# A change to a kernel

A Trainium2 kernel in Tile for eight cores. Each change is traced through the code before it is run; then its result is given, and at the end why.

## The inputs

From the reference program:

~~~python
kernel_name = 'mk_adj_preln_d1_adj_r2_1a02b4'
_drawn_inputs = setup_float32
def setup_float32(seed: int=0):
    np.random.seed(seed)
    _w = jnp.asarray
    def _rec_inputs():
        import jax
        import jax.numpy as jnp
        _gk = jax.random.key(0)
        x = -0.0002928 + 1 * jax.random.normal(jax.random.fold_in(_gk, 1), (16, 512, 256), jnp.float32)
        _a = jax.random.bernoulli(jax.random.fold_in(_gk, 2), 0.03125, (512, 512))
        _a = jnp.logical_or(_a, jnp.swapaxes(_a, -1, -2))
        _a = jnp.logical_or(_a, jnp.eye(512, dtype=bool))
        _af = _a.astype(jnp.float32)
        adj = _af
        return (x, adj)
    x, adj = _rec_inputs()
    def _L0_gnn_setup():
        import jax, jax.numpy as jnp
        import numpy as np
        B, N, D, H = (4, 1024, 256, 8)
        HD = D // H
        key = jax.random.key(0)
        ks = jax.random.split(key, 10)
        x = jax.random.normal(ks[0], (B, N, D), dtype=jnp.float32)
        adj = (jax.random.uniform(ks[1], (N, N)) < 0.1).astype(jnp.float32)
        s = 1.0 / np.sqrt(D)
        Wq = jax.random.normal(ks[2], (D, D), dtype=jnp.float32) * s
        Wk = jax.random.normal(ks[3], (D, D), dtype=jnp.float32) * s
        Wv = jax.random.normal(ks[4], (D, D), dtype=jnp.float32) * s
        Wo = jax.random.normal(ks[5], (D, D), dtype=jnp.float32) * s
        bq = jnp.zeros((D,), jnp.float32)
        bk = jnp.zeros((D,), jnp.float32)
        bv = jnp.zeros((D,), jnp.float32)
        bo = jnp.zeros((D,), jnp.float32)
        return {'x': x, 'adj': adj, 'Wq': Wq, 'bq': bq, 'Wk': Wk, 'bk': bk, 'Wv': Wv, 'bv': bv, 'Wo': Wo, 'bo': bo}
    _L0_gnn_all = _L0_gnn_setup()
    _L0_gnn_in = {k: v for k, v in _L0_gnn_all.items() if k in ('Wq', 'bq', 'Wk', 'bk', 'Wv', 'bv', 'Wo', 'bo')}
    del _L0_gnn_all
    return {'x': x, 'adj': adj, 'L0_gnn_Wq': _L0_gnn_in['Wq'], 'L0_gnn_bq': _L0_gnn_in['bq'], 'L0_gnn_Wk': _L0_gnn_in['Wk'], 'L0_gnn_bk': _L0_gnn_in['bk'], 'L0_gnn_Wv': _L0_gnn_in['Wv'], 'L0_gnn_bv': _L0_gnn_in['bv'], 'L0_gnn_Wo': _L0_gnn_in['Wo'], 'L0_gnn_bo': _L0_gnn_in['bo']}
def setup_float32(seed=0):
    import zlib
    import numpy as np
    out = dict(_drawn_inputs(seed))
    spreads = {'L0_gnn_bq': (0.0, 0.8),
     'L0_gnn_bk': (0.0, 0.8),
     'L0_gnn_bv': (0.0, 0.1),
     'L0_gnn_bo': (0.0, 0.1)}
    factors = {}
    for name, (base, spread) in spreads.items():
        noise = np.random.default_rng([zlib.crc32(name.encode()), seed]).standard_normal(out[name].shape)
        drawn = base * np.exp(spread * noise) if base else spread * noise
        out[name] = jnp.asarray(drawn.astype(out[name].dtype))
    for name, factor in factors.items():
        out[name] = (out[name] * factor).astype(out[name].dtype)
    return out
def setup_inputs():
    return {k: jnp.asarray(v).astype(jnp.bfloat16) for k, v in setup_float32(0).items()}
~~~

## The kernel

This version passes the check below.

~~~python
import math
from collections import defaultdict
from contextlib import ExitStack
import concourse.bass as bass
import concourse.tile as tile
from concourse import masks, mybir
from concourse.libnrt import (
    PhysicalAddress,
    get_dma_mask_from_physical,
    logical_to_physical_core_id,
)
BF16 = mybir.dt.bfloat16
F32 = mybir.dt.float32
ACT = mybir.ActivationFunctionType
ALU = mybir.AluOpType
ENG = mybir.EngineType
NB, N, D, H, HD = 2, 512, 256, 8, 32
SCALE = 1.0 / math.sqrt(HD)
EPS = 1e-5
CHUNKS = [(0, 0, 2), (0, 2, 2), (1, 0, 2), (1, 2, 1), (1, 3, 1)]
POOL_MASKS = {1, 3, 8, 11}
PE_MASKS = {5, 7, 10, 13, 31, 30}
def input_shard_spec():
    return {"x": (("core_a", "core_b", "hbm"), None, None)}
def bcast(ap, axis, n):
    shape = list(ap.shape)
    return ap.unsqueeze(axis).broadcast_to([*shape[:axis], n, *shape[axis:]])
def root_of(arm):
    phys = logical_to_physical_core_id(arm.logical - arm.logical % 8, arm.node_id_4)
    return phys, PhysicalAddress.from_phys(phys, node_id=arm.node_id_4)
def kernel(tc: tile.TileContext, ins: dict, outs: list) -> None:
    nc = tc.nc
    x, adj = ins["x"], ins["adj"]
    out = outs[0]
    with (
        tc.sbuf_pool(name="const", bufs=1) as cp,
        tc.sbuf_pool(name="work", bufs=1) as wp,
        tc.psum_pool(name="ps", bufs=3) as ps,
        tc.psum_pool(name="acc", bufs=1) as pacc,
        ExitStack() as order,
    ):
        order.enter_context(tc.manual_schedule(engines={ENG.PE, ENG.Activation, ENG.DVE, ENG.Pool}))
        nc.scalar.preload_act_table_set("natural_log_exp_and_others")
        xs = cp.tile([128, NB, 4, D], BF16, name="xs")
        w = {}
        for k in ("q", "k", "v", "o"):
            w[k] = cp.tile([128, 2, D], BF16, name="w" + k)
        brow = cp.tile([6, 128], BF16, name="brow")
        bob = cp.tile([128, D], BF16, name="bob")
        adjs = cp.tile([128, 4, N], BF16, name="adjs")
        xv = x[:, :, :].rearrange("b (p t) f -> b p t f", t=4)
        av_ = adj[:, :].rearrange("(p t) k -> p t k", t=4)
        def load_w(eng, k):
            eng.dma_start(out=w[k][:], in_=ins["L0_gnn_W" + k][:, :].rearrange("(c p) e -> p c e", p=128))
        def load_b(eng, i, k):
            eng.dma_start(out=brow[2 * i : 2 * i + 2, :], in_=ins["L0_gnn_b" + k][:].rearrange("(c p) -> c p", p=128))
        nc.sync.dma_start(out=xs[:, 0, 0:2], in_=xv[0, :, 0:2])
        nc.sync.dma_start(out=xs[:, 0, 2:4], in_=xv[0, :, 2:4])
        load_w(nc.sync, "q")
        load_w(nc.sync, "k")
        for i, k in enumerate(("q", "k", "v")):
            load_b(nc.sync, i, k)
        nc.sync.dma_start(out=adjs[:, 0:2], in_=av_[:, 0:2])
        load_w(nc.sync, "v")
        nc.sync.dma_start(out=xs[:, 1], in_=xv[1])
        nc.sync.dma_start(out=adjs[:, 2:4], in_=av_[:, 2:4])
        load_w(nc.sync, "o")
        nc.sync.dma_start(out=bob[:], in_=ins["L0_gnn_bo"][:].unsqueeze(0).broadcast_to([128, D]))
        junk = cp.tile([128, N], BF16, name="junk")
        nc.vector.memset(junk[:], 0.0)
        epst = cp.tile([128, 1], F32, name="epst")
        nc.vector.memset(epst[:], EPS)
        ident = cp.tile([128, 128], BF16, name="ident")
        masks.make_identity(nc, ident[:])
        ones = cp.tile([128, 32], BF16, name="ones")
        nc.vector.memset(ones[:], 1.0)
        qT = cp.tile([128, 2, NB, N], BF16, name="qT")
        kT = cp.tile([128, 2, NB, N], BF16, name="kT")
        vv = cp.tile([128, NB, 4, D], BF16, name="vv")
        adjT = cp.tile([128, 4, N], BF16, name="adjT")
        negT = cp.tile([128, 4, N], BF16, name="negT")
        hT = cp.tile([128, NB, 2, N], BF16, name="hT")
        h = cp.tile([128, NB, 4, D], BF16, name="h")
        st = cp.tile([128, NB, 4, 6], F32, name="st")
        mv = cp.tile([128, NB, 4, 2], F32, name="mv")
        rstd = cp.tile([128, NB, 4], F32, name="rstd")
        bcol = cp.tile([128, 6], F32, name="bcol")
        bvc = cp.tile([128, 2], BF16, name="bvc")
        bo2 = cp.tile([128, D], F32, name="bo2")
        xb = cp.tile([128, NB, 4, D], F32, name="xb")
        recv = cp.tile([128, 8, NB * 4, D], BF16, name="recv")
        yall = cp.tile([128, NB * 4, D], BF16, name="yall")
        def slot(name, shape, dt=F32):
            return ps.tile(shape, dt, tag="s", name=name)
        def ln_stats(b, t):
            nc.vector.bn_stats(out=st[:, b, t, :], in_=xs[:, b, t, :])
            nc.vector.bn_aggr(out=mv[:, b, t, :], in_=st[:, b, t, :])
        def ln_rstd(b, t0, n):
            r = rstd[:, b, t0 : t0 + n]
            nc.scalar.activation(out=r, in_=mv[:, b, t0 : t0 + n, 1], func=ACT.Ln, bias=epst[:], scale=1.0)
            nc.scalar.activation(out=r, in_=r, func=ACT.Exp, scale=-0.5)
        def ln_apply(eng, b, t):
            eng.tensor_scalar(
                out=h[:, b, t, :], in0=xs[:, b, t, :], scalar1=mv[:, b, t, 0:1], scalar2=rstd[:, b, t : t + 1],
                op0=ALU.subtract, op1=ALU.mult,
            )
        def h_transpose(b, g):
            pt = slot("pt", [128, 2, 256], BF16)
            for i in range(2):
                for c in range(2):
                    nc.tensor.transpose(
                        pt[:, c, i * 128 : (i + 1) * 128], h[:, b, 2 * g + i, c * 128 : (c + 1) * 128], ident[:]
                    )
            return pt
        def hsl(b, g):
            return hT[:, b, :, g * 256 : (g + 1) * 256]
        def proj(b, g, which):
            p = slot("pqk", [128, len(which), 2, 256])
            for i, k in enumerate(which):
                for t in range(2):
                    for c in range(2):
                        nc.tensor.matmul(
                            p[:, i, t, :], w[k][:, c, t * 128 : (t + 1) * 128], hT[:, b, c, g * 256 : (g + 1) * 256],
                            start=c == 0, stop=c == 1,
                        )
            return p
        def evac(eng, b, g, k, t, p):
            dst = (qT if k == "q" else kT)[:, t, b, g * 256 : (g + 1) * 256]
            col = bcol[:, (0 if k == "q" else 2) + t : (1 if k == "q" else 3) + t]
            if eng is nc.scalar:
                nc.scalar.activation(out=dst, in_=p, func=ACT.Identity, bias=col)
            else:
                nc.vector.tensor_scalar_add(dst, p, col)
        def v_proj(b, g):
            p = slot("pv", [128, 2, D])
            for i in range(2):
                t = 2 * g + i
                for c in range(2):
                    nc.tensor.matmul(
                        p[:, i, :], hT[:, b, c, t * 128 : (t + 1) * 128], w["v"][:, c, :], start=c == 0, stop=c == 1
                    )
            nc.vector.tensor_copy(vv[:, b, 2 * g : 2 * g + 2], p[:])
        def adj_transpose(g, kts):
            p = slot("pa", [128, len(kts), 256], BF16)
            for i, kt in enumerate(kts):
                for j in range(2):
                    nc.tensor.transpose(p[:, i, j * 128 : (j + 1) * 128], adjs[:, 2 * g + j, kt::4], ident[:])
            sl = (slice(None), slice(kts[0], kts[-1] + 1), slice(g * 256, (g + 1) * 256))
            nc.vector.tensor_copy(adjT[sl], p[:])
        def neg_mask(eng, kt, g):
            sl = (slice(None), kt, slice(g * 256, (g + 1) * 256))
            eng.tensor_scalar(
                out=negT[sl], in0=adjT[sl], scalar1=-1.0, scalar2=1e9, op0=ALU.add, op1=ALU.mult
            )
        slots = []
        first, last = {}, {}
        for c, (b, t0, nt) in enumerate(CHUNKS):
            first[c] = len(slots)
            nk = 2 // nt
            slots += [(c, (k0, nk), jp) for k0 in range(0, 4, nk) for jp in range(2)]
            last[c] = len(slots) - 1
        S, P, ACC = {}, {}, {}
        done = defaultdict(int)
        def geometry(i):
            c, (k0, nk), jp = slots[i]
            b, t0, nt = CHUNKS[c]
            return c, b, k0, nk, jp, t0 * 128, nt * 128
        def scores(i):
            c, b, k0, nk, jp, q0, qn = geometry(i)
            s = slot("s", [128, 2, 2, nk, qn])
            pem = i in PE_MASKS
            if pem:
                for a in range(2):
                    nc.tensor.matmul(
                        s[:, a], ident[:], bcast(negT[:, k0 : k0 + nk, q0 : q0 + qn], 1, 2),
                        start=True, stop=False, skip_group_check=True,
                    )
            for e in range(nk):
                for t in range(2):
                    for a in range(2):
                        j = 2 * jp + a
                        nc.tensor.matmul(
                            s[:, a, t, e, :],
                            kT[32 * j : 32 * j + 32, t, b, (k0 + e) * 128 : (k0 + e + 1) * 128],
                            qT[32 * j : 32 * j + 32, t, b, q0 : q0 + qn],
                            start=not pem, stop=True, skip_group_check=pem,
                        )
            S[i] = s
        def exps(i):
            c, b, k0, nk, jp, q0, qn = geometry(i)
            p = wp.tile([128, 2, 2, nk, qn], BF16, tag="p", bufs=8, name="p")
            nc.scalar.activation(out=p[:], in_=S.pop(i)[:], func=ACT.Exp, scale=SCALE)
            P[i] = p
        def mask(i):
            if i in PE_MASKS:
                return
            c, b, k0, nk, jp, q0, qn = geometry(i)
            eng = nc.gpsimd if i in POOL_MASKS else nc.vector
            pv = P[i][:].rearrange("k a t e q -> k (a t) e q")
            eng.tensor_tensor(out=pv, in0=pv, in1=bcast(adjT[:, k0 : k0 + nk, q0 : q0 + qn], 1, 4), op=ALU.mult)
        def attend(i):
            c, b, k0, nk, jp, q0, qn = geometry(i)
            if c not in ACC:
                ACC[c] = (pacc.tile([128, 2, qn], F32, tag="av", name="av"), pacc.tile([128, 2, qn], F32, tag="sm", name="sm"))
            av, sm = ACC[c]
            p = P.pop(i)
            for e in range(nk):
                for t in range(2):
                    for a in range(2):
                        j = 2 * jp + a
                        done[c, j, "v"] += 1
                        nc.tensor.matmul(
                            av[32 * j : 32 * j + 32, t, :],
                            vv[:, b, k0 + e, (4 * t + j) * 32 : (4 * t + j) * 32 + 32],
                            p[:, a, t, e, :],
                            start=done[c, j, "v"] == 1, stop=done[c, j, "v"] >= 7, skip_group_check=True,
                        )
                for a in range(2):
                    j = 2 * jp + a
                    done[c, j, "s"] += 1
                    nc.tensor.matmul(
                        sm[32 * j : 32 * j + 32, :, :], ones[:], p[:, a, :, e, :],
                        start=done[c, j, "s"] == 1, stop=done[c, j, "s"] == 4,
                    )
        AT = {}
        def normalize(c):
            qn = CHUNKS[c][2] * 128
            av, sm = ACC[c]
            rs = wp.tile([128, 2, qn], F32, tag="rs", bufs=2, name="rs")
            nc.scalar.activation(out=rs[:], in_=sm[:], func=ACT.Ln)
            nc.scalar.activation(out=rs[:], in_=rs[:], func=ACT.Exp, scale=-1.0)
            at = wp.tile([128, 2, qn], BF16, tag="at", bufs=2, name="at")
            nc.vector.tensor_tensor(out=at[:], in0=av[:], in1=rs[:], op=ALU.mult)
            AT[c] = at
        def project_out(c):
            b, t0, nt = CHUNKS[c]
            at = AT[c]
            yp = slot("yp", [128, nt, D])
            for i in range(nt):
                for t in range(2):
                    nc.tensor.matmul(
                        yp[:, i, :], at[:, t, i * 128 : (i + 1) * 128], w["o"][:, t, :], start=t == 0, stop=t == 1
                    )
            nc.vector.tensor_tensor(
                out=yall[:, 4 * b + t0 : 4 * b + t0 + nt], in0=yp[:], in1=xb[:, b, t0 : t0 + nt, :], op=ALU.add
            )
        def residual_bias():
            pbo = slot("pbo", [128, D])
            for c in range(2):
                nc.tensor.matmul(
                    pbo[:], bvc[:, c : c + 1].broadcast_to([128, 128]), w["o"][:, c, :], start=c == 0, stop=c == 1
                )
            nc.vector.tensor_tensor(out=bo2[:], in0=pbo[:], in1=bob[:], op=ALU.add)
        def residual(b, g):
            nc.gpsimd.tensor_tensor(
                out=xb[:, b, 2 * g : 2 * g + 2], in0=xs[:, b, 2 * g : 2 * g + 2], in1=bcast(bo2[:], 1, 2), op=ALU.add
            )
        warm = slot("warm", [128, 2, N])
        for i in range(8):
            nc.tensor.matmul(warm[:, 0, :], junk[:, :128], junk[:], start=True, stop=True)
        ln_stats(0, 0)
        ln_stats(0, 1)
        ln_rstd(0, 0, 2)
        ln_stats(0, 2)
        ln_apply(nc.vector, 0, 0)
        ln_apply(nc.vector, 0, 1)
        ln_stats(0, 3)
        ln_rstd(0, 2, 2)
        pt0 = h_transpose(0, 0)
        nc.scalar.activation(out=hsl(0, 0)[:, 0], in_=pt0[:, 0], func=ACT.Relu)
        nc.vector.tensor_scalar_max(hsl(0, 0)[:, 1], pt0[:, 1], 0.0)
        ln_apply(nc.vector, 0, 2)
        ln_apply(nc.vector, 0, 3)
        pb = slot("pb", [128, 6], BF16)
        nc.tensor.transpose(pb[:], brow[:], ident[:6, :6])
        nc.vector.tensor_copy(bcol[:], pb[:])
        p0 = proj(0, 0, "qk")
        for t in range(2):
            evac(nc.scalar, 0, 0, "q", t, p0[:, 0, t])
            evac(nc.vector, 0, 0, "k", t, p0[:, 1, t])
        pt1 = h_transpose(0, 1)
        nc.vector.tensor_scalar_max(hsl(0, 1), pt1[:], 0.0)
        scores(0)
        adj_transpose(0, [0, 1])
        scores(1)
        side = defaultdict(list)
        def at_step(i, fn, *args):
            side[i].append((fn, args))
        def k_half1():
            p = proj(0, 1, "k")
            for t in range(2):
                evac(nc.vector, 0, 1, "k", t, p[:, 0, t])
        def q_half1():
            p = proj(0, 1, "q")
            for t in range(2):
                evac(nc.vector, 0, 1, "q", t, p[:, 0, t])
        def h1(g):
            pt = h_transpose(1, g)
            nc.vector.tensor_scalar_max(hsl(1, g), pt[:], 0.0)
        def proj1(g, k):
            p = proj(1, g, k)
            for t in range(2):
                evac(nc.vector, 1, g, k, t, p[:, 0, t])
        at_step(0, k_half1)
        at_step(0, v_proj, 0, 0)
        at_step(1, v_proj, 0, 1)
        at_step(1, adj_transpose, 0, [2, 3])
        at_step(2, neg_mask, nc.vector, 2, 0)
        at_step(2, neg_mask, nc.vector, 3, 0)
        at_step(4, q_half1)
        at_step(4, adj_transpose, 1, [0, 1])
        at_step(5, adj_transpose, 1, [2, 3])
        at_step(6, nc.vector.tensor_copy, bvc[:], bcol[:, 4:6])
        at_step(6, residual_bias)
        at_step(6, neg_mask, nc.vector, 1, 1)
        at_step(6, residual, 0, 0)
        at_step(6, residual, 0, 1)
        at_step(7, ln_stats, 1, 0)
        at_step(7, ln_stats, 1, 1)
        at_step(8, neg_mask, nc.vector, 2, 1)
        at_step(8, ln_stats, 1, 2)
        at_step(8, ln_stats, 1, 3)
        at_step(8, ln_rstd, 1, 0, 4)
        for t in range(4):
            at_step(9, ln_apply, nc.gpsimd, 1, t)
        at_step(11, h1, 0)
        at_step(12, h1, 1)
        at_step(12, proj1, 0, "q")
        at_step(12, proj1, 0, "k")
        at_step(13, proj1, 1, "k")
        at_step(13, v_proj, 1, 0)
        at_step(14, neg_mask, nc.gpsimd, 3, 1)
        at_step(14, v_proj, 1, 1)
        at_step(17, proj1, 1, "q")
        at_step(15, residual, 1, 0)
        at_step(15, residual, 1, 1)
        n = len(slots)
        due = defaultdict(list)
        for i, (c, kt, jp) in enumerate(slots):
            lag = 3 if i in POOL_MASKS else 1
            when = i + lag
            if c:
                when = max(when, first[c] + (3 if CHUNKS[c][2] == 2 else 2))
            due[when].append(i)
        norm_at = {last[c] + 2: c for c in range(len(CHUNKS))}
        out_at = {last[c] + 3: c for c in range(len(CHUNKS))}
        for i in range(n + 4):
            if i + 2 < n:
                scores(i + 2)
            if i < n:
                exps(i)
            if i in norm_at:
                normalize(norm_at[i])
            if i < n:
                mask(i)
            for k in due[i]:
                attend(k)
            if i in out_at:
                project_out(out_at[i])
            for fn, args in side[i]:
                fn(*args)
        order.close()
        ov = out[:, :, :].rearrange("(r b) (p t) f -> p r b t f", b=NB, t=4)
        with tc.collective(
            replica_groups=[list(range(8))], shared_outs=[recv[:]], sems=len(CHUNKS)
        ) as cc:
            for arm in tc.SwitchCoreId([ENG.Pool, ENG.SP]):
                rank = arm.logical % 8
                rphys, rpa = root_of(arm)
                if rank:
                    em = get_dma_mask_from_physical(int(arm) % 128, rphys)
                    for c, (b, t0, nt) in enumerate(CHUNKS):
                        u = 4 * b + t0
                        cc.remote_dma(
                            recv[:, rank, u : u + nt, :].rearrange("p t f -> p (t f)"),
                            yall[:, u : u + nt, :].rearrange("p t f -> p (t f)"),
                            remote_sem=cc.sems[c], pid=rpa.pnc, routing_id=rpa.rid, dma_engine_mask=em,
                        )
                else:
                    cc.wait_entry_barrier(synchronizes=[recv[:]])
                    base = arm.logical
                    total = sum(
                        bin(get_dma_mask_from_physical(logical_to_physical_core_id(base + r, arm.node_id_4), rphys)).count("1")
                        for r in range(1, 8)
                    )
                    for c, (b, t0, nt) in enumerate(CHUNKS):
                        u = 4 * b + t0
                        nc.sync.dma_start(out=ov[:, 0, b, t0 : t0 + nt, :], in_=yall[:, u : u + nt, :])
                        cc.wait_inc(cc.sems[c], total, acquire=[recv[:, :, u : u + nt, :]])
                        nc.sync.dma_start(out=ov[:, 1:8, b, t0 : t0 + nt, :], in_=recv[:, 1:8, u : u + nt, :])
~~~

## The check

Each version is built for the chip and then run in the instruction-level simulator with its race detector on. The run must end, and the outputs must be finite and agree with the reference within bounds. A version can fail by a data race, a semaphore race, a deadlock, NaN or inf, wrong values, a read of memory that it has not written, or a refusal by the build. The simulator fills memory that was never written with NaN and refuses most reads of bytes that still belong to an earlier tile. Tile gives a tile its slot at its first write; tiles of one tag take their slots in the order in which the code first writes them, while other ready work may be reordered; a deadlock over slots is found when the kernel is built. The race detector takes semaphore waits and drains, with what follows from them, as order. Queue order serves between TensorE's matmuls and transposes, except in the row-tile case below; on another engine it does not order a compute instruction's write after an earlier compute instruction's read, whatever the distance. It also counts as data races, when nothing orders them, two engines on one PSUM bank and 32-partition quadrant, reads included; two matmuls from different row tiles of one tiling mode into one bank and quadrant; and two Pool instructions in which different Q7 cores both read or both write the same 16 partitions, the cores being counted from each operand's start partition. A wait on an engine's compute instruction covers its earlier compute instructions. Most reads of SBUF or PSUM bytes last written under another tensor's name are refused, padding included.

## Change 1, to the kernel above

~~~diff
--- before.py
+++ after.py
@@ -18,8 +18,8 @@
 SCALE = 1.0 / math.sqrt(HD)
 EPS = 1e-5
 CHUNKS = [(0, 0, 2), (0, 2, 2), (1, 0, 2), (1, 2, 1), (1, 3, 1)]
-POOL_MASKS = {1, 3, 8, 11}
-PE_MASKS = {5, 7, 10, 13, 31, 30}
+POOL_MASKS = {1, 3, 8, 12, 14}
+PE_MASKS = {4, 5, 10, 11, 26, 27, 30, 31}
 def input_shard_spec():
     return {"x": (("core_a", "core_b", "hbm"), None, None)}
 def bcast(ap, axis, n):
@@ -35,7 +35,8 @@
     with (
         tc.sbuf_pool(name="const", bufs=1) as cp,
         tc.sbuf_pool(name="work", bufs=1) as wp,
-        tc.psum_pool(name="ps", bufs=3) as ps,
+        tc.psum_pool(name="ps", bufs=2) as ps,
+        tc.psum_pool(name="aux", bufs=2) as pa,
         tc.psum_pool(name="acc", bufs=1) as pacc,
         ExitStack() as order,
     ):
@@ -92,61 +93,68 @@
         yall = cp.tile([128, NB * 4, D], BF16, name="yall")
         def slot(name, shape, dt=F32):
             return ps.tile(shape, dt, tag="s", name=name)
-        def ln_stats(b, t):
-            nc.vector.bn_stats(out=st[:, b, t, :], in_=xs[:, b, t, :])
-            nc.vector.bn_aggr(out=mv[:, b, t, :], in_=st[:, b, t, :])
+        def aux(name, shape, dt=F32):
+            return pa.tile(shape, dt, tag="x", name=name)
+        def acc(tag, name, shape, dt=F32):
+            return pacc.tile(shape, dt, tag=tag, name=name)
+        def ln_stats(b, t, n):
+            for i in range(t, t + n):
+                nc.vector.bn_stats(out=st[:, b, i, :], in_=xs[:, b, i, :])
+            for i in range(t, t + n):
+                nc.vector.bn_aggr(out=mv[:, b, i, :], in_=st[:, b, i, :])
         def ln_rstd(b, t0, n):
             r = rstd[:, b, t0 : t0 + n]
             nc.scalar.activation(out=r, in_=mv[:, b, t0 : t0 + n, 1], func=ACT.Ln, bias=epst[:], scale=1.0)
             nc.scalar.activation(out=r, in_=r, func=ACT.Exp, scale=-0.5)
-        def ln_apply(eng, b, t):
-            eng.tensor_scalar(
+        def ln_apply(b, t):
+            nc.vector.tensor_scalar(
                 out=h[:, b, t, :], in0=xs[:, b, t, :], scalar1=mv[:, b, t, 0:1], scalar2=rstd[:, b, t : t + 1],
                 op0=ALU.subtract, op1=ALU.mult,
             )
+        T = {}
         def h_transpose(b, g):
-            pt = slot("pt", [128, 2, 256], BF16)
+            T["h", b, g] = pt = aux("pt", [128, 2, 256], BF16)
             for i in range(2):
                 for c in range(2):
                     nc.tensor.transpose(
                         pt[:, c, i * 128 : (i + 1) * 128], h[:, b, 2 * g + i, c * 128 : (c + 1) * 128], ident[:]
                     )
-            return pt
-        def hsl(b, g):
-            return hT[:, b, :, g * 256 : (g + 1) * 256]
-        def proj(b, g, which):
-            p = slot("pqk", [128, len(which), 2, 256])
-            for i, k in enumerate(which):
-                for t in range(2):
-                    for c in range(2):
-                        nc.tensor.matmul(
-                            p[:, i, t, :], w[k][:, c, t * 128 : (t + 1) * 128], hT[:, b, c, g * 256 : (g + 1) * 256],
-                            start=c == 0, stop=c == 1,
-                        )
-            return p
-        def evac(eng, b, g, k, t, p):
-            dst = (qT if k == "q" else kT)[:, t, b, g * 256 : (g + 1) * 256]
-            col = bcol[:, (0 if k == "q" else 2) + t : (1 if k == "q" else 3) + t]
-            if eng is nc.scalar:
-                nc.scalar.activation(out=dst, in_=p, func=ACT.Identity, bias=col)
-            else:
-                nc.vector.tensor_scalar_add(dst, p, col)
+        def h_relu(b, g):
+            nc.vector.tensor_scalar_max(hT[:, b, :, g * 256 : (g + 1) * 256], T.pop(("h", b, g))[:], 0.0)
+        def proj(b, g, k, p=None):
+            T[k, b, g] = p = p or aux("pqk", [128, 2, 256])
+            for t in range(2):
+                for c in range(2):
+                    nc.tensor.matmul(
+                        p[:, t, :], w[k][:, c, t * 128 : (t + 1) * 128], hT[:, b, c, g * 256 : (g + 1) * 256],
+                        start=c == 0, stop=c == 1,
+                    )
+        def evac(eng, b, g, k):
+            p = T.pop((k, b, g))
+            for t in range(2):
+                dst = (qT if k == "q" else kT)[:, t, b, g * 256 : (g + 1) * 256]
+                i = (0 if k == "q" else 2) + t
+                if eng is nc.scalar:
+                    nc.scalar.activation(out=dst, in_=p[:, t], func=ACT.Identity, bias=bcol[:, i : i + 1])
+                else:
+                    nc.vector.tensor_scalar_add(dst, p[:, t], bcol[:, i : i + 1])
         def v_proj(b, g):
-            p = slot("pv", [128, 2, D])
+            T["v", b, g] = p = aux("pv", [128, 2, D])
             for i in range(2):
                 t = 2 * g + i
                 for c in range(2):
                     nc.tensor.matmul(
                         p[:, i, :], hT[:, b, c, t * 128 : (t + 1) * 128], w["v"][:, c, :], start=c == 0, stop=c == 1
                     )
-            nc.vector.tensor_copy(vv[:, b, 2 * g : 2 * g + 2], p[:])
-        def adj_transpose(g, kts):
-            p = slot("pa", [128, len(kts), 256], BF16)
-            for i, kt in enumerate(kts):
+        def v_evac(b, g):
+            nc.vector.tensor_copy(vv[:, b, 2 * g : 2 * g + 2], T.pop(("v", b, g))[:])
+        def adj_transpose(g, k0):
+            T["a", g, k0] = p = aux("pa", [128, 2, 256], BF16)
+            for i in range(2):
                 for j in range(2):
-                    nc.tensor.transpose(p[:, i, j * 128 : (j + 1) * 128], adjs[:, 2 * g + j, kt::4], ident[:])
-            sl = (slice(None), slice(kts[0], kts[-1] + 1), slice(g * 256, (g + 1) * 256))
-            nc.vector.tensor_copy(adjT[sl], p[:])
+                    nc.tensor.transpose(p[:, i, j * 128 : (j + 1) * 128], adjs[:, 2 * g + j, k0 + i :: 4], ident[:])
+        def adj_evac(g, k0):
+            nc.vector.tensor_copy(adjT[:, k0 : k0 + 2, g * 256 : (g + 1) * 256], T.pop(("a", g, k0))[:])
         def neg_mask(eng, kt, g):
             sl = (slice(None), kt, slice(g * 256, (g + 1) * 256))
             eng.tensor_scalar(
@@ -201,7 +209,11 @@
         def attend(i):
             c, b, k0, nk, jp, q0, qn = geometry(i)
             if c not in ACC:
-                ACC[c] = (pacc.tile([128, 2, qn], F32, tag="av", name="av"), pacc.tile([128, 2, qn], F32, tag="sm", name="sm"))
+                if qn == 256:
+                    ACC[c] = (acc("av", "av", [128, 2, qn])[:], acc("sm", "sm", [128, 2, qn])[:])
+                else:
+                    both = acc("av" if c % 2 else "sm", "avsm", [128, 4, qn])
+                    ACC[c] = (both[:, 0:2], both[:, 2:4])
             av, sm = ACC[c]
             p = P.pop(i)
             for e in range(nk):
@@ -220,145 +232,143 @@
                     done[c, j, "s"] += 1
                     nc.tensor.matmul(
                         sm[32 * j : 32 * j + 32, :, :], ones[:], p[:, a, :, e, :],
-                        start=done[c, j, "s"] == 1, stop=done[c, j, "s"] == 4,
+                        start=done[c, j, "s"] == 1 and qn == 256, stop=done[c, j, "s"] == 4, skip_group_check=True,
                     )
         AT = {}
         def normalize(c):
             qn = CHUNKS[c][2] * 128
             av, sm = ACC[c]
             rs = wp.tile([128, 2, qn], F32, tag="rs", bufs=2, name="rs")
-            nc.scalar.activation(out=rs[:], in_=sm[:], func=ACT.Ln)
+            nc.scalar.activation(out=rs[:], in_=sm, func=ACT.Ln)
             nc.scalar.activation(out=rs[:], in_=rs[:], func=ACT.Exp, scale=-1.0)
             at = wp.tile([128, 2, qn], BF16, tag="at", bufs=2, name="at")
-            nc.vector.tensor_tensor(out=at[:], in0=av[:], in1=rs[:], op=ALU.mult)
+            nc.vector.tensor_tensor(out=at[:], in0=av, in1=rs[:], op=ALU.mult)
             AT[c] = at
         def project_out(c):
             b, t0, nt = CHUNKS[c]
             at = AT[c]
-            yp = slot("yp", [128, nt, D])
+            T["y", c] = yp = aux("yp", [128, nt, D])
             for i in range(nt):
                 for t in range(2):
                     nc.tensor.matmul(
                         yp[:, i, :], at[:, t, i * 128 : (i + 1) * 128], w["o"][:, t, :], start=t == 0, stop=t == 1
                     )
+        def finish_y(c):
+            b, t0, nt = CHUNKS[c]
             nc.vector.tensor_tensor(
-                out=yall[:, 4 * b + t0 : 4 * b + t0 + nt], in0=yp[:], in1=xb[:, b, t0 : t0 + nt, :], op=ALU.add
+                out=yall[:, 4 * b + t0 : 4 * b + t0 + nt], in0=T.pop(("y", c))[:], in1=xb[:, b, t0 : t0 + nt, :], op=ALU.add
             )
-        def residual_bias():
-            pbo = slot("pbo", [128, D])
+        def bias_matmul():
+            T["bo"] = pbo = aux("pbo", [128, D])
             for c in range(2):
                 nc.tensor.matmul(
                     pbo[:], bvc[:, c : c + 1].broadcast_to([128, 128]), w["o"][:, c, :], start=c == 0, stop=c == 1
                 )
-            nc.vector.tensor_tensor(out=bo2[:], in0=pbo[:], in1=bob[:], op=ALU.add)
+        def bias_add():
+            nc.vector.tensor_tensor(out=bo2[:], in0=T.pop("bo")[:], in1=bob[:], op=ALU.add)
         def residual(b, g):
             nc.gpsimd.tensor_tensor(
                 out=xb[:, b, 2 * g : 2 * g + 2], in0=xs[:, b, 2 * g : 2 * g + 2], in1=bcast(bo2[:], 1, 2), op=ALU.add
             )
         warm = slot("warm", [128, 2, N])
-        for i in range(8):
+        for i in range(9):
             nc.tensor.matmul(warm[:, 0, :], junk[:, :128], junk[:], start=True, stop=True)
-        ln_stats(0, 0)
-        ln_stats(0, 1)
+        ln_stats(0, 0, 2)
         ln_rstd(0, 0, 2)
-        ln_stats(0, 2)
-        ln_apply(nc.vector, 0, 0)
-        ln_apply(nc.vector, 0, 1)
-        ln_stats(0, 3)
+        ln_stats(0, 2, 2)
+        ln_apply(0, 0)
+        ln_apply(0, 1)
+        pc = [aux(f"pt0{c}", [128, 256], BF16) for c in range(2)]
+        for c in range(2):
+            for i in range(2):
+                nc.tensor.transpose(pc[c][:, i * 128 : (i + 1) * 128], h[:, 0, i, c * 128 : (c + 1) * 128], ident[:])
         ln_rstd(0, 2, 2)
-        pt0 = h_transpose(0, 0)
-        nc.scalar.activation(out=hsl(0, 0)[:, 0], in_=pt0[:, 0], func=ACT.Relu)
-        nc.vector.tensor_scalar_max(hsl(0, 0)[:, 1], pt0[:, 1], 0.0)
-        ln_apply(nc.vector, 0, 2)
-        ln_apply(nc.vector, 0, 3)
+        nc.scalar.activation(out=hT[:, 0, 0, 0:256], in_=pc[0][:], func=ACT.Relu)
+        nc.vector.tensor_scalar_max(hT[:, 0, 1, 0:256], pc[1][:], 0.0)
         pb = slot("pb", [128, 6], BF16)
         nc.tensor.transpose(pb[:], brow[:], ident[:6, :6])
         nc.vector.tensor_copy(bcol[:], pb[:])
-        p0 = proj(0, 0, "qk")
-        for t in range(2):
-            evac(nc.scalar, 0, 0, "q", t, p0[:, 0, t])
-            evac(nc.vector, 0, 0, "k", t, p0[:, 1, t])
-        pt1 = h_transpose(0, 1)
-        nc.vector.tensor_scalar_max(hsl(0, 1), pt1[:], 0.0)
+        ln_apply(0, 2)
+        ln_apply(0, 3)
+        proj(0, 0, "q", acc("av", "pq0", [128, 2, 256]))
+        proj(0, 0, "k", acc("sm", "pk0", [128, 2, 256]))
+        evac(nc.scalar, 0, 0, "q")
+        evac(nc.vector, 0, 0, "k")
+        h_transpose(0, 1)
+        h_relu(0, 1)
+        adj_transpose(0, 0)
         scores(0)
-        adj_transpose(0, [0, 1])
-        scores(1)
-        side = defaultdict(list)
-        def at_step(i, fn, *args):
-            side[i].append((fn, args))
-        def k_half1():
-            p = proj(0, 1, "k")
-            for t in range(2):
-                evac(nc.vector, 0, 1, "k", t, p[:, 0, t])
-        def q_half1():
-            p = proj(0, 1, "q")
-            for t in range(2):
-                evac(nc.vector, 0, 1, "q", t, p[:, 0, t])
-        def h1(g):
-            pt = h_transpose(1, g)
-            nc.vector.tensor_scalar_max(hsl(1, g), pt[:], 0.0)
-        def proj1(g, k):
-            p = proj(1, g, k)
-            for t in range(2):
-                evac(nc.vector, 1, g, k, t, p[:, 0, t])
-        at_step(0, k_half1)
-        at_step(0, v_proj, 0, 0)
-        at_step(1, v_proj, 0, 1)
-        at_step(1, adj_transpose, 0, [2, 3])
-        at_step(2, neg_mask, nc.vector, 2, 0)
-        at_step(2, neg_mask, nc.vector, 3, 0)
-        at_step(4, q_half1)
-        at_step(4, adj_transpose, 1, [0, 1])
-        at_step(5, adj_transpose, 1, [2, 3])
-        at_step(6, nc.vector.tensor_copy, bvc[:], bcol[:, 4:6])
-        at_step(6, residual_bias)
-        at_step(6, neg_mask, nc.vector, 1, 1)
-        at_step(6, residual, 0, 0)
-        at_step(6, residual, 0, 1)
-        at_step(7, ln_stats, 1, 0)
-        at_step(7, ln_stats, 1, 1)
-        at_step(8, neg_mask, nc.vector, 2, 1)
-        at_step(8, ln_stats, 1, 2)
-        at_step(8, ln_stats, 1, 3)
-        at_step(8, ln_rstd, 1, 0, 4)
+        adj_evac(0, 0)
+        pe, ot = defaultdict(list), defaultdict(list)
+        def do(where, i, fn, *args):
+            where[i].append((fn, args))
+        do(pe, 0, proj, 0, 1, "k")
+        do(ot, 0, evac, nc.vector, 0, 1, "k")
+        do(pe, 0, v_proj, 0, 0)
+        do(ot, 1, v_evac, 0, 0)
+        do(pe, 1, v_proj, 0, 1)
+        do(ot, 2, v_evac, 0, 1)
+        do(pe, 1, adj_transpose, 0, 2)
+        do(ot, 2, adj_evac, 0, 2)
+        do(ot, 2, neg_mask, nc.vector, 2, 0)
+        do(ot, 3, ln_stats, 1, 0, 1)
+        do(pe, 3, proj, 0, 1, "q")
+        do(ot, 4, evac, nc.vector, 0, 1, "q")
+        do(pe, 3, adj_transpose, 1, 0)
+        do(ot, 4, adj_evac, 1, 0)
+        do(pe, 4, adj_transpose, 1, 2)
+        do(ot, 5, adj_evac, 1, 2)
+        do(ot, 5, neg_mask, nc.vector, 1, 1)
+        do(ot, 4, nc.vector.tensor_copy, bvc[:], bcol[:, 4:6])
+        do(pe, 5, bias_matmul)
+        do(ot, 5, ln_stats, 1, 1, 1)
+        do(ot, 6, bias_add)
+        do(ot, 6, residual, 0, 0)
+        do(ot, 6, residual, 0, 1)
+        do(ot, 7, ln_stats, 1, 2, 1)
+        do(ot, 8, ln_stats, 1, 3, 1)
+        do(ot, 9, ln_rstd, 1, 0, 4)
         for t in range(4):
-            at_step(9, ln_apply, nc.gpsimd, 1, t)
-        at_step(11, h1, 0)
-        at_step(12, h1, 1)
-        at_step(12, proj1, 0, "q")
-        at_step(12, proj1, 0, "k")
-        at_step(13, proj1, 1, "k")
-        at_step(13, v_proj, 1, 0)
-        at_step(14, neg_mask, nc.gpsimd, 3, 1)
-        at_step(14, v_proj, 1, 1)
-        at_step(17, proj1, 1, "q")
-        at_step(15, residual, 1, 0)
-        at_step(15, residual, 1, 1)
+            do(ot, 9 + t // 2, ln_apply, 1, t)
+        do(pe, 11, h_transpose, 1, 0)
+        do(ot, 11, h_relu, 1, 0)
+        do(pe, 12, h_transpose, 1, 1)
+        do(ot, 12, h_relu, 1, 1)
+        do(pe, 12, proj, 1, 0, "q")
+        do(ot, 13, evac, nc.vector, 1, 0, "q")
+        do(pe, 13, proj, 1, 0, "k")
+        do(ot, 14, evac, nc.vector, 1, 0, "k")
+        do(pe, 14, proj, 1, 1, "k")
+        do(ot, 15, evac, nc.vector, 1, 1, "k")
+        do(pe, 15, v_proj, 1, 0)
+        do(ot, 16, v_evac, 1, 0)
+        do(pe, 16, v_proj, 1, 1)
+        do(ot, 17, v_evac, 1, 1)
+        do(pe, 17, proj, 1, 1, "q")
+        do(ot, 18, evac, nc.vector, 1, 1, "q")
+        do(ot, 18, neg_mask, nc.vector, 3, 1)
+        do(ot, 14, residual, 1, 0)
+        do(ot, 14, residual, 1, 1)
         n = len(slots)
         due = defaultdict(list)
-        for i, (c, kt, jp) in enumerate(slots):
-            lag = 3 if i in POOL_MASKS else 1
-            when = i + lag
-            if c:
-                when = max(when, first[c] + (3 if CHUNKS[c][2] == 2 else 2))
-            due[when].append(i)
-        norm_at = {last[c] + 2: c for c in range(len(CHUNKS))}
-        out_at = {last[c] + 3: c for c in range(len(CHUNKS))}
-        for i in range(n + 4):
-            if i + 2 < n:
-                scores(i + 2)
+        for i, (c, ks, jp) in enumerate(slots):
+            lag = 4 if i in POOL_MASKS else 1 if i in PE_MASKS else 2
+            due[max(i + lag, first[c] + 3 if c in (1, 2) else first[c] + 2 if c == 3 else 0)].append(i)
+        for c in range(len(CHUNKS)):
+            l = max(i for i in due if any(slots[k][0] == c for k in due[i]))
+            ot[l + 1].append((normalize, (c,)))
+            pe[l + 3].insert(0, (project_out, (c,)))
+            ot[l + 4].insert(0, (finish_y, (c,)))
+        for i in range(n + 8):
+            if i + 1 < n:
+                scores(i + 1)
+            for k in due[i]:
+                attend(k)
+            for fn, args in pe[i] + ot[i]:
+                fn(*args)
             if i < n:
                 exps(i)
-            if i in norm_at:
-                normalize(norm_at[i])
-            if i < n:
                 mask(i)
-            for k in due[i]:
-                attend(k)
-            if i in out_at:
-                project_out(out_at[i])
-            for fn, args in side[i]:
-                fn(*args)
         order.close()
         ov = out[:, :, :].rearrange("(r b) (p t) f -> p r b t f", b=NB, t=4)
         with tc.collective(
~~~

### Trace

1. Diff walk, in order.
- POOL_MASKS becomes {1,3,8,12,14}; PE_MASKS becomes {4,5,10,11,26,27,30,31}, which decides which parts of `negT` are read.
- Pool "ps" drops to 2 bufs; new pool "aux" has 2 bufs, tag "x".
- Helpers split into a PE part and an evacuation part, joined by dict `T`. `ln_stats` takes a count.
- `attend` for qn=128 puts av and sm in one tile [128,4,128], tag "av" for c=3 and "sm" for c=4, and sm never uses start there.
- `normalize` takes APs; `project_out` is split with `finish_y`; the bias work is split.
- Prologue: 9 warm matmuls, `pc` tiles for transposes, `pq0`/`pk0` in the acc tags.
- Side table is replaced by `pe` and `ot`; the neg_mask calls change.
- Main loop: scores one ahead, attends before exps, new lags, normalize at l+1, n+8 trips.

2. PSUM space. A score tile is 2·2·1·256·4 = 4096 B (with nt=1, 2·2·2·128·4 = 4096 B), so 2 banks; two of them take 4. The largest aux tile is [128,2,256] F32 = 2048 B; two take 2 banks. av and sm take one each. Total 8 banks of 8, so it fits exactly.

3. Does the shared avsm bank break accumulation? For c=3, jp=0, e=0: t=0,a=0 writes quadrant 0 with `start=done[c, j, "v"] == 1` true; a=1 does the same for quadrant 1. t=1 follows without start, onto cleared bits, and overwrites. sm then writes columns 2:4 of the same quadrant without start, also onto cleared bits, so it overwrites; e=1 accumulates. The first matmul in each bank and quadrant is the only one with start, and the columns are disjoint, which is the first idiom the Trainium skill's PSUM page gives. On the reading side, `at` multiplies after the Exp that produces `rs`, which follows the Ln read of the same bank, so ACT and DVE are ordered.

4. Row tiles in scores: for each a, `s[:, a]` is 2·nk·qn·4 = 2048 B, one bank, and only row tile j=2jp+a writes it. A reuse of the slot waits for the exp that read the previous tile. Nothing unordered there.

5. Slot numbering. c=0: 0-7 (k=i//2), c=1: 8-15, c=2: 16-23, each with nk=1. c=3 has nk=2: 24,25 at k0=0; 26,27 at k0=2. c=4: 28,29 at k0=0; 30,31 at k0=2. n=32.

6. Attend timing against the acc tags. c=0: the last is slot 7 at trip 9, normalize at ot[10]; c=1 starts at 11. c=1: slot 12 is due at 16, slot 14 at 18, slot 15 at 17, so l=18 and normalize(1) sits in ot[19]. c=2: slots 16 and 17 are due at 19, and the loop emits attends before `pe[i] + ot[i]`. So does the first write of ACC[2] precede the read of ACC[1] in the code, and does that deadlock? PE waits for the release of the c=1 tiles. normalize(1) needs c=1 attends up to trip 18, exps(18) ahead of it on ACT (scores(18), emitted at trip 17), and on DVE mask(18) and the evacuation of proj at pe[17]. All the PE work it needs stands before the waiting attend. exps(19) comes after. No cycle appears.

7. The same shape at 26: slot 23 is due at 25, normalize(2) is in ot[26], attend(24) is at 26. normalize(2) needs exps(25), whose scores were emitted at trip 24. No cycle. c=4 takes "sm" at trip 30, after normalize(2). The last events are c=4: l=32, project_out at 35, finish_y at 36, inside 40 trips.

8. Aux slots. Prologue: pt00, pt01, pt, pa, each freed by a relu, max or copy already emitted or dependent only on earlier PE work. Trip 1: v_proj(0,1) needs the k evacuation of ot[0]; adj_transpose(0,2) needs v_evac(0,0) of ot[1], whose producer is pe[0]. Trip 12: project_out(0), h_transpose(1,1), proj q; even if q takes the slot of yp0, finish_y at ot[13] needs no PE work behind q. This drains.

9. Readers of adjT and vv. mask(0) reads k=0, filled by `adj_evac(0, 0)`. Slots 6,7 read k=3, filled at ot[2]. Slot 8 needs g=1, filled at ot[4]; k=2,3 at ot[5]. attend(0) at trip 2 reads vv tile 0, written at ot[1]; attend(4) at trip 5 reads tile 2, written at ot[2]. scores(4) at trip 3 reads kT half 1, evacuated at ot[0]. Every one has its writer first.

10. Readers of negT: `bcast(negT[:, k0 : k0 + nk, q0 : q0 + qn], 1, 2)`.
- 4,5: k=2, columns 0:256.
- 10,11: k=1, columns 256:512.
- 26,27: k=2:4, columns 256:384.
- 30,31: k=2:4, columns 384:512.
Writers after the change: neg_mask(2,0) at ot[2], before scores(4) at trip 3; neg_mask(1,1) at ot[5], before scores(10) at trip 9; neg_mask(3,1) at ot[18], before scores(26) at trip 25. Is there a writer of k=2 at g=1? The removed table had `at_step(8, neg_mask, nc.vector, 2, 1)`; the new one has no such call. `neg_mask` takes one kt as an integer, so (3,1) writes only plane 3. No memset of `negT` exists.

11. Consequence: `scores(26)`, emitted at trip 25, feeds `negT[:, 2, 256:384]` as the moving operand of the identity matmul. Those bytes were never written, on any schedule. If the read were let through, the NaN fill would enter the sums and then the exp and the output; the cause met first is the read itself. Slots 27, 30 and 31 repeat it.

12. Weighing. The banks, the shared accumulator and the slot order hold. The certain fault is the missing producer for plane 2 of the second half of `negT`, which slots 26, 27, 30 and 31 read. The forecast is a failure at the read of never-written SBUF in scores(26); a NaN report is the nearest alternative name for the same event.

Verdict before the run: it reads memory that it has not written, or goes out of bounds (chance of passing: 3 in 100).

### Result

The version read memory that it had not written, or went out of bounds.

~~~text
concourse.bass_interp.WorkerFailure: Worker process crashed during simulation: 1 (exit code 1), 2 (exit code 1), 3 (exit code 1), 4 (exit code 1), 5 (exit code 1), 6 (exit code 1), 7 (exit code 1), 8 (exit code 1)
Worker 1 raised RuntimeError: Attempt to read data for sbuf tensor negT_148 (id: 22) accessed memory that's partially uninitialized
(The other workers' errors are in this exception's `raised`, and on stderr.)
~~~

## Trying a fix

Steps 10 and 11 found it. In `negT_148`, plane 3 of columns 256:512 is written but plane 2 is not, so `scores(26)` reads a partially uninitialized range. The repair must supply `neg_mask` for (2, 1) before trip 25; beside (3, 1) it covers all four readers.

~~~diff
--- before.py
+++ after.py
@@ -347,4 +347,5 @@
         do(pe, 17, proj, 1, 1, "q")
         do(ot, 18, evac, nc.vector, 1, 1, "q")
+        do(ot, 18, neg_mask, nc.vector, 2, 1)
         do(ot, 18, neg_mask, nc.vector, 3, 1)
         do(ot, 14, residual, 1, 0)
~~~

The added call fills plane 2, columns 256:512, from `adjT` written at `ot[5]`, seven trips before `scores(26)` is emitted. It takes no new tile and no PSUM, and DVE waits there on nothing that PE has yet to do. The remaining risk is a fault in the chunks from slot 26 on, which the first run never reached, such as the shared `avsm` bank; its start flags and reads recount clean. Chance of passing: 88 in 100.

The patched version passed the check.

The run confirms that the missing call was the fault of the first run and that no second one stood behind it in the simulator; the patched version was not run on a chip. The patch cures the fault and gives up no part of the change. By the code, `ot[8]`, the step at which the call stood in the old table, would serve as well, since `adjT` is filled at `ot[5]`; that placement was not run.

## Why change 1 failed

The check's text gives the rule: a version can fail by a read of memory that it has not written. `neg_mask` fills one plane of one 256-column half per call, so each plane that a slot of `PE_MASKS` reads needs its own call. Before the change, `at_step(8, neg_mask, nc.vector, 2, 1)` wrote plane 2 of these columns for slots 13, 30 and 31.

A chip would be harmed too (not run): by the code, leftover SBUF bytes would be added to the scores in place of the mask term, so the attention weights would be undefined.

The trace in hindsight. The forecast was right, and by the real cause. Step 10 decided it, by matching the planes and columns that each slot in `PE_MASKS` reads to the remaining `neg_mask` calls; step 11 followed it to the refused read. One clause of step 4 is false: in the slots of `PE_MASKS` the identity matmul, which spans all 128 rows, also writes each bank of `s`, so row tile j is not its only writer. The conclusion of step 4 stands, since that matmul is of another tiling mode and queue order serves. The recount agrees on 8 banks, the due trips (last attends at 9, 18, 25, 28 and 32), the normalize trips and the slot planes. The patched version adds only the one call and passes, so in the simulator it also settles the doubt closed in step 3, the shared accumulator bank; a deadlock over slots, the doubt of steps 6, 7 and 8, is found when the kernel is built, and the first run was already past its build.

To carry over. When a change rewrites a schedule table or the set of slots that use a precomputed mask, list every plane and column range those slots read, and find for each a remaining call that writes it earlier.
